# A change to a kernel

A Trainium2 kernel in raw Bass. Each change is traced through the code before it is run; then its result is given, and at the end why.

## The inputs

From the reference program:

~~~python
kernel_name = 'mk_gnn_ffn_d1_gnn_r8_6fe119'
~~~

The reference program's inputs, by name, type and shape:

~~~text
x: float32 [6250, 256]
src: int32 [200000]
dst: int32 [200000]
edge_attr_2: float32 [200000, 2]
L0_gnn_W_forward: float32 [64, 256]
L0_gnn_W_reverse: float32 [64, 256]
L0_gnn_attn_forward: float32 [1, 4, 64]
L0_ffn_gate_w: float32 [256, 16]
L0_ffn_gate_b: float32 [16]
L0_ffn_w1: float32 [16, 256, 512]
L0_ffn_b1: float32 [16, 512]
L0_ffn_w2: float32 [16, 512, 256]
L0_ffn_b2: float32 [16, 256]
L0_ffn_gamma: float32 [256]
L0_ffn_beta: float32 [256]
~~~

## The kernel

This version passes the check below. Parts that the changes do not touch are left out, as marked.

~~~python
from contextlib import ExitStack
import concourse.bass as bass
# ... lines 3 to 8 stand in the diff
ACT = mybir.ActivationFunctionType
AX = mybir.AxisListType
ds = bass.ds
P = 128
N = 6250
D = 256
HD = 64
HEADS = 4
NT = -(-N // P)
NP = NT * P
# ... lines 19 to 21 left out
TRIPLE = 3
PARTS = [0, 3] + list(range(6, NT, 6)) + [NT]
NPART = len(PARTS) - 1
assert all(p % TRIPLE == 0 for p in PARTS[:-1])
MOST = max(b - a for a, b in zip(PARTS, PARTS[1:]))
assert NG * U == NT and NG % 2 == 1
EDGES = 200000
K = 16
CHUNK = K * P
RING = 2
EARLY = 1
EARLY_SETS = 8
NCH = -(-EDGES // (CHUNK * RING)) * RING
NIT = NCH // RING
W = 16
WSH = 4
UPC = 8
# ... lines 39 to 54 stand in the diff
COLS = HD + HEADS
ROW = 2 * COLS
# ... lines 57 to 59 left out
F = 512
KC = D // P
FC = F // P
# ... lines 63 to 65 left out
NJ = (2 * N + E * (P - 1)) // P + 1
# ... lines 67 to 71 left out
SLOTS = E * CAP + P
XROW = D + 3
# ... lines 74 to 78 left out
def after(eng, sem, count):
    if isinstance(count, int) and count <= 0:
        return
    eng.wait_ge(sem, count)
# ... lines 83 to 100 left out
    step(NG - 1, 0, NG // 2)
# ... lines 102 to 108 stand in the diff
    dispatched = nc.dram_tensor("dispatched", (SLOTS, XROW), F32).ap()
    expert_rows = nc.dram_tensor("expert_rows", (2 * NP, D), F32).ap()
    with ExitStack() as whole:
        def tensors(ctx):
            def sb(name, shape, dt=F32):
                return ctx.enter_context(nc.sbuf_tensor(name, shape, dt))
            def ps(name, shape, dt=F32):
                return ctx.enter_context(nc.psum_tensor(name, shape, dt))
            def sem(name):
                return ctx.enter_context(nc.semaphore(name))
            return sb, ps, sem
        sb, _, sem = tensors(whole)
        ident = sb("ident", [P, P])
# ... lines 122 to 128 stand in the diff
        more_turns = sb("more_turns", [1, 1], I32)
        run_end = sb("run_end", [1, E], I32)
        pad_row = sb("pad_row", [P, XROW])
        sent = [sem("rows_sent0"), sem("rows_sent1")]
        shared = sb("shared", [P, max(HEADS * (NP + W), E * FC * D + R5 * KC * F + E * FC + D + E * D)])
# ... lines 134 to 142 left out
        s_x = [sem(f"x_loaded{v}") for v in range(4)]
# ... lines 144 to 148 left out
        with ExitStack() as graph:
            gsb, _, _ = tensors(graph)
            acc = shared[0:MSG, 0:HEADS * (NP + W)].rearrange("p (h n) -> p h n", h=HEADS)
            run_max = gsb("run_max", [P, K, HEADS])
            neg_shift = gsb("neg_shift", [P, 1])
# ... lines 154 to 162 left out
            constants = sem("constants3")
# ... lines 164 to 206 stand in the diff
            dst_i = dst_rel[:, :].bitcast(I32)
            attn_sb = sb("attn_sb", [HD, HEADS])
            w_all = sb("w_all", [P, KC, ROW])
            stats = sb("stats", [P, 2, MOST, 6])
# ... lines 211 to 213 left out
            x_tr = lohi[:, :, :].rearrange("p m n -> p (m n)")[:, 0:3 * 2 * D]\
# ... lines 215 to 229 stand in the diff
            lohi_c = sb("lohi_c", [P, 2, 7])
            row = [lohi[0:1, 0, :], lohi[0:1, 1, :], behind[0:1, :]]
# ... lines 232 to 235 left out
            p_xt = ps("p_xt", [P, 3, 512])
# ... lines 237 to 241 left out
            s_edge = sem("destinations_and_edge_weights_loaded")
            s_w = sem("weights_loaded")
            s_ident = sem("ident_ready")
            s_chain = sem("dve_steps")
            s_eps = sem("eps_ready")
            s_bn = sem("stats_ready")
# ... lines 248 to 253 left out
            s_tabc = [sem("table_tiles_copied_act"), sem("table_tiles_copied_dve")]
# ... lines 255 to 260 stand in the diff
            s_lohi = sem("range_steps")
            s_ten = sem("maxima_columns")
            s_tenc = sem("maxima_reduced")
            s_shift = sem("shift_value")
            s_init = sem("pool_steps")
            s_hot = sem("one_hot_sources_moved")
# ... lines 267 to 275 left out
            def copied(n):
# ... lines 277 to 306 stand in the diff
                a, b = PARTS[i], PARTS[i + 1]
                return dram[a * P:b * P, :].rearrange("(u p) d -> p u d", p=P)
# ... lines 309 to 315 stand in the diff
                                 tr.rearrange("(c p) f -> p c f", p=P)).then_inc(s_w, 16)
                sp.dma_start(attn_sb[:, :], g["attn_t"]).then_inc(s_w, 16)
                for i in range(NPART):
                    after(sp, s_x[i % 4], 16 * (i // 4))
                    load(i)
                    if i == 1:
                        sp.dma_start(hot_key[0:NF // 3, :, :].bitcast(I32),
                                     g["src_hot"].rearrange("(a b) p -> a b p", b=3)).then_inc(s_hot, 16)
# ... lines 324 to 330 stand in the diff
                    sp.dma_start(rows_of(table, i), tab[:, i % 4, 0:PARTS[i + 1] - PARTS[i], :])\
# ... lines 332 to 342 stand in the diff
                pool.wait_ge(s_init, 1)
                pool.affine_select(out=ident[:, :], in_=ident[:, :], compare_op=ALU.not_equal, fill=1.0,
                                   base=0, pattern=[[-1, P]], channel_multiplier=1).then_inc(s_ident, 1)
                pool.memset(ones[:, :], 1.0).then_inc(s_ident, 1)
                pool.iota(iota_w[:, :], pattern=[[1, W]], base=0, channel_multiplier=0,
# ... lines 348 to 355 stand in the diff
                pool.tensor_copy(third[:, 0, :], third[:, 0, :].bitcast(I32)).then_inc(s_init, 1)
                pool.wait_ge(s_init, 4)
                for m in range(2):
                    pool.tensor_scalar(late[m], source, float((m + 1) * GP * P), float(GP * P), ALU.is_ge, ALU.mult)\
                        .then_inc(s_init, 1)
                for m in range(2):
                    pool.tensor_scalar(third[:, m + 1, :], third[:, 0, :], float((m + 1) * GP * P), None, ALU.is_ge)\
                        .then_inc(s_init, 1)
                pool.wait_ge(s_init, 8)
                pool.tensor_tensor(source, source, late[0], ALU.subtract).then_inc(s_init, 1)
                pool.tensor_scalar(third[:, 0, :], third[:, 1, :], -1.0, 1.0, ALU.mult, ALU.add).then_inc(s_init, 1)
# ... lines 367 to 395 stand in the diff
            def _(act):
                def copy(q):
# ... lines 398 to 401 left out
                    act.activation(x_tr[:, q % 3, 0:n, :, :].rearrange("p w c n -> p (w c n)"),
                                   p_xt[:, q % 3, 0:n * D], ACT.Copy).then_inc(s_xtc, 1)
                def table_copy(j):
                    i = part_of[TRIPLE * j]
                    act.wait_ge(s_tab, j + 1)
                    act.wait_ge(s_rstd, i + 1)
# ... lines 408 to 414 stand in the diff
                        last = act.activation(tab[:, i % 4, u, :], p_tab[:, j % 3, m * ROW:(m + 1) * ROW], ACT.Copy,
                                              scale=rstd[:, i % 4, u:u + 1])
                    last.then_inc(s_tabc[0], 1)
                def deviation(i):
                    n = PARTS[i + 1] - PARTS[i]
                    act.wait_ge(s_mv, i + 1)
                    if i >= 4:
                        for copies, m in copied_part(i - 4):
                            act.wait_ge(copies, m)
                    act.activation(rstd[:, i % 4, 0:n], mv[:, i % 3, 0:n, 1], ACT.Sqrt, bias=eps[:, 0:1])\
                       .then_inc(s_sd, 1)
# ... lines 426 to 439 stand in the diff
                for q in range(pairs):
# ... lines 441 to 447 left out
                    if q >= 2 and deviated < NPART and 2 * q >= PARTS[deviated - 1]:
                        deviation(deviated)
# ... lines 450 to 457 stand in the diff
                    deviated += 1
# ... lines 459 to 469 stand in the diff
                for _ in range(16):
                    pe.transpose(p_tab[:, 2, 0:P], ident[:, :], ident[:, :])
# ... lines 472 to 476 left out
                last.then_inc(s_wp, 1)
                def transpose(q):
                    after(pe, s_xtc, q - 2)
                    for t in pair(q):
# ... lines 481 to 487 stand in the diff
                    q, j, m = t // 2, t // TRIPLE, t % TRIPLE
# ... lines 489 to 491 left out
                    if m == 0 and j >= 3:
                        copies, n = copied(j - 2)[0 if by_act(j) else 1]
# ... lines 494 to 542 left out
            def _(dve):
                done = [0]
                def link(ins):
                    done[0] += 1
                    ins.then_inc(s_chain, 1)
                    dve.wait_ge(s_chain, done[0])
# ... lines 549 to 555 stand in the diff
                                           p_a[:, 2 * d * HEADS:2 * (d + 1) * HEADS]
# ... lines 557 to 559 left out
                dve.wait_ge(s_wp, 2)
# ... lines 561 to 564 left out
                def statistics(i, first, last):
                    dve.wait_ge(s_x[i % 4], 16 * (i // 4 + 1))
# ... lines 567 to 573 stand in the diff
                    after(dve, s_sd, i - 2)
# ... lines 575 to 581 left out
                def table_copy(j):
# ... lines 583 to 585 left out
                    dve.wait_ge(s_rstd, i + 1)
# ... lines 587 to 593 stand in the diff
                       .then_inc(s_tabc[1], 1)
                def largest(i):
                    n = PARTS[i + 1] - PARTS[i]
                    for copies, m in copied_part(i):
                        dve.wait_ge(copies, m)
# ... lines 599 to 625 left out
                        largest(i - 1)
# ... lines 627 to 651 stand in the diff
                dve.tensor_reduce(lohi[:, 0, :], by_unit, AX.X, ALU.min).then_inc(s_lohi, 1)
# ... lines 653 to 659 stand in the diff
                    dve.tensor_reduce(lohi_c[0:UB, m, :], of[0:UB, :, :].rearrange("p a (b q) -> p (a b) q", q=P)
                                      [:, 0:7, :], AX.X, op).then_inc(s_lohi, 1)
                dve.wait_ge(s_mp, 2)
                dve.tensor_reduce(ten_max[:, :], p_d[0:10, 0:P], AX.X, ALU.max).then_inc(s_tenc, 1)
# ... lines 664 to 668 left out
                by_chunk = [row[m].rearrange("p (c u) -> p c u", u=UPC) for m in range(3)]
# ... lines 670 to 710 left out
        with ExitStack() as ctx:
            sb, ps, sem = tensors(ctx)
# ... lines 713 to 717 left out
            rel_x = sb("rel_x", [P, K])
# ... lines 719 to 727 stand in the diff
            iota_p = p_dve[:, 0:W]
            rev_p = p_dve[:, W:W + K * HEADS].rearrange("p (k h) -> p k h", k=K)
            group_p = p_dve[:, W + K * HEADS:W + K * HEADS + GP]
            attr_p = p_attr[:, 0:2 * K].rearrange("p (d k) -> p d k", d=2)
            ex_p = p_ex[:, 0:K * HEADS].rearrange("p (k h) -> p k h", k=K)
            turns = sem("pool_turns")
            attr_ready = sem("edge_weights_ready")
# ... lines 735 to 746 left out
            x_hot = sem("extra_hot_ready")
# ... lines 748 to 753 stand in the diff
                loaded = begin(0)
                for s in range(begun, RING):
                    step(s, s, 0, loaded)
                with eng.Fori(1, NIT - 2) as it:
                    loaded = begin(it)
                    for s in range(RING):
                        step(it * RING + s, s, it, loaded)
                for it in range(NIT - 2, NIT):
                    loaded = begin(it)
# ... lines 763 to 768 left out
            def whole(it):
                return isinstance(it, int) and it == NIT - 1
            def all_rows(eng, c, s, it):
                eng.wait_ge(gathered[s], arrived(c, it))
# ... lines 773 to 786 stand in the diff
            def load_own(eng, ap, most):
# ... lines 788 to 797 left out
                return last
# ... lines 799 to 811 stand in the diff
            def _(pool):
                def step(c, s, it, _):
                    pool.wait_ge(index_ready[s], 16 * (it + 1))
# ... lines 815 to 831 left out
                chunks(pool, lambda it: None, step, EARLY)
            @block.scalar
# ... lines 834 to 851 stand in the diff
                chunks(act, lambda it: None, step)
            @block.tensor
            def _(pe):
# ... lines 855 to 885 stand in the diff
                def begin(it):
                    return load_own(dve, extras[:, ds(it * RING, RING)], EXTRA * (MAXWIN + 2))
                def first_of(word):
                    return nc.s_assert_within(word & (EXTRA - 1), 0, NP - 1)
                def add_window(psum, node):
# ... lines 891 to 898 stand in the diff
                                      attr_p[:, 0, :].unsqueeze(2).broadcast_to([P, K, COLS]), ALU.mult)\
                       .then_inc(fwd_part, 1)
                    dve.tensor_tensor(p_part[:, :, :], rows[:, s, :, COLS:COLS + HD],
                                      attr_p[:, 1, :].unsqueeze(2).broadcast_to([P, K, HD]), ALU.mult)\
                       .then_inc(rev_part, 1)
# ... lines 904 to 909 stand in the diff
# ... lines 910 to 915 left out
                    dve.tensor_tensor(raw[:, :, :], rows[:, s, :, HD:COLS], rev_p, ALU.add).then_inc(raw_ready, 1)
# ... lines 917 to 924 stand in the diff
                    dve.tensor_tensor(run_max[:, 0:real, :], run_max[:, 0:real, :], score[:, 0:real, :], ALU.max)\
# ... lines 926 to 932 left out
                    dve.tensor_tensor(
                        hot_ex[:, :, :, :],
                        hot[:, :, :].unsqueeze(2).broadcast_to([P, K, HEADS, W]),
# ... lines 936 to 960 stand in the diff
                        after(dve, added, c * UPC + u)
                        add_window(p_win[0:MSG, u * HEADS * W:(u + 1) * HEADS * W], words[u])\
                            .then_inc(added, 1)
                def extra_windows(c, s, word):
                    with dve.If(word > EXTRA - 1):
                        ahead, = load(dve, before[:, ds(c, 1)], NCH * (MAXWIN + 1))
# ... lines 967 to 995 left out
                dve.sem_inc(hot_built, 2 * HOT)
                dve.tensor_copy(iota_p, iota_w[:, :]).then_inc(s_iota, 1)
                dve.wait_ge(s_ident, 4)
# ... lines 999 to 1006 stand in the diff
        g[n] for n in ("token_rows", "expert_f", "expert_of_tile", "row_of_tile", "more_turns", "run_end",
                       "pad_row", "dispatched"))
    ident, ones, eps, acc, run_max, neg_shift, sent, routed, padded = (
# ... lines 1010 to 1015 left out
    with ExitStack() as ctx:
        brief, ps, sem = tensors(ctx)
        sb = g["node_sb"]
# ... lines 1019 to 1024 left out
        stats = sb("stats3", [P, U, 6])
# ... lines 1026 to 1045 left out
        spare = sb("spare", [P, E * NT + (2 + E) * NJ])
# ... lines 1047 to 1070 left out
        s_chain = sem("dve_steps3")
# ... lines 1072 to 1075 left out
        s_bn = sem("stats_ready3")
# ... lines 1077 to 1470 left out
def stage_experts(nc, tensors, g):
    block = g["block"]
    token_rows, expert_of_tile, row_of_tile, more_turns, expert_f, sent = (
        g[n] for n in ("token_rows", "expert_of_tile", "row_of_tile", "more_turns", "expert_f", "sent"))
    run_end, pad_row = g["run_end"], g["pad_row"]
    ident, eps, dispatched, expert_rows, w2_sb, w2_loaded, routed, padded, returned = (
        g[n] for n in ("ident", "eps", "dispatched", "expert_rows", "w2_sb", "w2_loaded", "routed", "padded",
                       "returned"))
    with ExitStack() as ctx:
        sb, ps, sem = tensors(ctx)
# ... lines 1481 to 1494 left out
        p_x = ps("p_x4", [P, 2, 512])
# ... lines 1496 to 1532 left out
        def load(eng, of, i, first, n, most=E - 1):
# ... lines 1534 to 1590 left out
                    state["row"] = load(sp, row_of_tile, i, AHEAD, 1 if last else R5, E * CAP)
# ... lines 1592 to 1729 left out
            def finish(j, r, e):
                dve.wait_ge(s_y, j + 1)
                dve.tensor_tensor(p_y[:, r % 2, 0:D], p_y[:, r % 2, 0:D], tile_row(b2_sb, e), ALU.add)\
                   .then_inc(s_biased, 1)
                dve.wait_ge(s_biased, j + 1)
                dve.wait_ge(s_weight, 4 * j + 4)
                dve.wait_ge(s_own, j + 1)
                dve.scalar_tensor_tensor(out=ys[:, r, :], in0=p_y[:, r % 2, 0:D], scalar=weight[:, r:r + 1],
                                         in1=own[:, r % 2, :], op0=ALU.mult, op1=ALU.add).then_inc(s_ys, 1)
# ... lines 1739 to 1749 left out
    with ExitStack() as ctx:
        sb, ps, sem = tensors(ctx)
        gamma = sb("gamma", [P, D])
        LOADED, STORED, KEPT, SUMS = 3, 2, 4, 4
# ... lines 1754 to 1763 left out
        stats = sb("stats5", [P, 2, U, 6])
# ... lines 1765 to 1775 left out
        s_bn = sem("stats_ready5")
# ... lines 1777 to 1919 left out
def tile_row(rows, t, at=0, n=D):
# ... lines 1921 to 1923 left out
def kernel(**inputs):
# ... lines 1925 to 1928 left out
    pad = NCH * CHUNK - EDGES
# ... lines 1930 to 1940 stand in the diff
        "w_rev": a["L0_gnn_W_reverse"],
# ... lines 1942 to 1964 left out
~~~

## The check

Each version is built for the chip and then run in the instruction-level simulator with its race detector on. The run must end, and the outputs must be finite and agree with the reference within bounds. A version can fail by a data race, a semaphore race, a deadlock, NaN or inf, wrong values, a read of memory that it has not written, or a refusal by the build. The simulator fills memory that was never written with NaN and refuses most reads of bytes that still belong to an earlier tile.

## Change 1, to the kernel above

~~~diff
--- before.py
+++ after.py
@@ -3,6 +3,7 @@
 from concourse import mybir
 F32 = mybir.dt.float32
 BF16 = mybir.dt.bfloat16
+F32R = mybir.dt.float32r
 I32 = mybir.dt.int32
 U32 = mybir.dt.uint32
 ALU = mybir.AluOpType
@@ -39,16 +40,16 @@
 KU = K // UPC
 NU = NCH * UPC
 UB = NU // 7
-HOT = 2
+FILL = 2
+HOT = 2 * FILL
 NF = HOT * (NIT - 1)
-KG = K - 1
+KG = K - FILL
 K_LAST = -(-(EDGES - (NCH - 1) * CHUNK) // P)
 GP = -(-NT // 3)
 HALF = -(-GP // 2)
 ORDER = list(range(HALF)) + list(range(NT - 2 * GP, GP)) + list(range(HALF, NT - 2 * GP))
-LEAD = 1
 EXTRA = 8192
-assert HOT == RING and EARLY < RING and NF % 3 == 0 and HALF <= NT - 2 * GP and UPC * HEADS * W <= 512
+assert HOT == FILL * RING and FILL == 2 and EARLY < RING and NF % 3 == 0 and HALF <= NT - 2 * GP and UPC * HEADS * W <= 512
 assert K_LAST > EARLY_SETS
 MAXWIN = NP // W
 MSG = HD + 1
@@ -102,7 +103,7 @@
 def unrolled(eng, step):
     for i in range(NG):
         step(i, i % 2, i // 2)
-def build(nc, x, src, src_hot, src_hot_t, dst, attr, w_fwd, w_rev, w_fwd_t, w_rev_t, attn_t, gate_w, gate_b,
+def build(nc, x, edge, src_hot, src_hot_t, dst, attr, w_fwd, w_rev, w_fwd_t, w_rev_t, attn_t, gate_w, gate_b,
           w1, b1, w2, b2, gamma, beta, out):
     table = nc.dram_tensor("node_table", (NP, ROW), F32).ap()
     keys = nc.dram_tensor("hot_keys", (HOT + NF, P), F32).ap()
@@ -122,7 +123,6 @@
         ones = sb("ones", [P, P])
         eps = sb("eps", [P, 1])
         iota_w = sb("iota_w", [P, W])
-        token_rows = sb("token_rows", [P, NT, D])
         expert_f = sb("expert_f", [P, NJ])
         expert_of_tile = sb("expert_of_tile", [1, NJ], I32)
         row_of_tile = sb("row_of_tile", [1, NJ], I32)
@@ -164,43 +164,50 @@
             run_known = sem("run_ends_ready")
             with ExitStack() as nodes:
                 node_sb, _, _ = tensors(nodes)
+                token_rows = node_sb("token_rows", [P, NT, D])
                 xs = node_sb("xs", [P, R5, XROW])
                 stage_nodes(nc, tensors, locals())
                 stage_experts(nc, tensors, locals())
 def stage_edges(nc, tensors, g):
     block = g["block"]
-    x, src, dst, attr, table, dispatched = (g[n] for n in ("x", "src", "dst", "attr", "table", "dispatched"))
-    ident, ones, eps, iota_w, token_rows, acc, run_max, neg_shift = (
-        g[n] for n in ("ident", "ones", "eps", "iota_w", "token_rows", "acc", "run_max", "neg_shift"))
+    x, edge, dst, attr, table, dispatched = (g[n] for n in ("x", "edge", "dst", "attr", "table", "dispatched"))
+    ident, ones, eps, iota_w, acc, run_max, neg_shift = (
+        g[n] for n in ("ident", "ones", "eps", "iota_w", "acc", "run_max", "neg_shift"))
     with ExitStack() as edges:
         esb, _, esem = tensors(edges)
-        attr_all = esb("attr_all", [P, 2, NCH * K])
+        parts = esb("parts", [P, NT, 2, ROW], F32R)
+        assert 2 * ROW >= D
+        x_at = NP + W
+        assert x_at + NT * D <= HEADS * (NP + W)
+        x_rows = g["shared"][:, x_at:x_at + NT * D].rearrange("p (t d) -> p t d", t=NT)
         dst_rel = esb("dst_rel", [P, NCH * K])
         firsts = esb("firsts", [1, NU], I32)
         extras = esb("extras", [1, NCH], I32)
         before = esb("before", [1, NCH], I32)
         behind = esb("behind", [P, NU])
         third = esb("third", [P, 3, NF])
-        key = esb("key", [P, HOT, P])
+        key = esb("key", [P, RING, FILL, P])
+        onehot = esb("onehot", [P, GP, P], F32R)
         group_first = esb("group_first", [P, GP])
-        key_ready = esem("keys_loaded")
+        key_ready = [esem(f"keys_loaded{s}") for s in range(RING)]
         early_rows = esem("early_rows_gathered")
         s_x, hot_rows, keys = (g[n] for n in ("s_x", "hot_rows", "keys"))
-        over_x = token_rows[:, :, :].rearrange("p t d -> p (t d)").bitcast(BF16)
-        parts = over_x[:, 0:NT * 3 * ROW].rearrange("p (t m r) -> p t m r", t=NT, m=3)
-        onehot = over_x[:, NT * 3 * ROW:NT * 3 * ROW + GP * P].rearrange("p (g e) -> p g e", g=GP)
-        assert NT * 3 * ROW + GP * P <= 2 * NT * D and 3 * ROW * 2 <= D * 4
-        index = esb("index", [P, RING, K], I32)
+        sources = 2 * NCH * K
+        assert 9 * P + 2 * D + sources <= NP + W
+        attr_head = g["shared"][:, 9 * P + 2 * D:9 * P + 2 * D + sources].rearrange("p (d c) -> p d c", d=2)
+        zeroed = esem("first_sums_zeroed")
+        x_zeroed = esem("other_sums_zeroed")
+        index = esb("index", [P, RING, 3, K], I32)
         rows = esb("rows", [P, RING, K, ROW])
         chunk_at = 4 * MOST * ROW - EARLY * K * ROW
-        assert EARLY_SETS * ROW <= chunk_at and chunk_at + 5 * NCH <= ((RING - EARLY) * K - 1) * ROW
+        assert EARLY_SETS * ROW <= chunk_at and chunk_at + 5 * NCH <= ((RING - EARLY) * K - FILL) * ROW
         index_ready = [esem(f"index_ready{s}") for s in range(RING)]
         gathered = [esem(f"gathered{s}") for s in range(RING)]
         prepared = esem("edges_prepared")
         def gather(pool, s, ks, done):
             for k in ks:
                 pool.indirect_dma_start(out=rows[:, s, k, :], out_offset=None, in_=table,
-                                        in_offset=bass.IndirectOffsetOnAxis(ap=index[:, s, k:k + 1], axis=0))\
+                                        in_offset=bass.IndirectOffsetOnAxis(ap=index[:, s, 0, k:k + 1], axis=0))\
                     .then_inc(done, 16)
         with ExitStack() as ctx:
             sb, ps, sem = tensors(ctx)
@@ -215,15 +222,10 @@
                 .rearrange("p (v w c n) -> p v w c n", v=3, w=2, c=KC)
             tab = rows[:, :, :, :].rearrange("p s k r -> p (s k r)")[:, 0:4 * MOST * ROW]\
                 .rearrange("p (v u r) -> p v u r", v=4, u=MOST)
-            spare = attr_all[:, :, :].rearrange("p d c -> p (d c)")
+            spare = g["shared"]
             hot_key = spare[:, 0:3 * P].rearrange("p (b e) -> p b e", b=3)
             hot_late = spare[:, 3 * P:9 * P].rearrange("p (m b e) -> p m b e", m=2, b=3)
             w_nat = spare[0:HD, 9 * P:9 * P + 2 * D].rearrange("p (d n) -> p d n", d=2)
-            rest = spare[:, 9 * P:9 * P + 2 * MOST * ROW].rearrange("p (v u r) -> p v u r", v=2, u=MOST)
-            LAST_PART = PARTS[NPART] - PARTS[NPART - 1]
-            rest_end = 9 * P + 2 * MOST * ROW
-            assert rest_end + LAST_PART * ROW <= 2 * NCH * K
-            last_rest = spare[:, rest_end:rest_end + LAST_PART * ROW].rearrange("p (u r) -> p u r", u=LAST_PART)
             tab_max = sb("tab_max", [P, 2, HEADS])
             ten = sb("ten", [P, 10])
             ten_max = sb("ten_max", [10, 1])
@@ -255,6 +257,7 @@
             s_max = sem("table_max_taken")
             s_stored = [sem(f"table_stored{v}") for v in range(4)]
             s_part = sem("table_parts_act")
+            s_low = sem("table_low_parts_dve")
             s_wp = sem("weight_steps_pe")
             s_wd = sem("weight_steps_dve")
             s_mp = sem("ranges_and_maxima_moved")
@@ -277,30 +280,9 @@
                 return (s_tabc[0], n // 3), (s_tabc[1], n - n // 3)
             def copied_part(i):
                 return copied(-(-PARTS[i + 1] // TRIPLE))
-            high_at, mid_at, rest_at, low_at = {}, {}, {}, {}
-            act_steps, pool_steps = 0, 12
-            for i in range(NPART + 2):
-                if i < NPART:
-                    act_steps += 1
-                    high_at[i] = act_steps
-                if i >= 2:
-                    act_steps += 1
-                    mid_at[i - 2] = act_steps
             LATE = NPART - 3
-            for i in range(LATE + 1):
-                if i < LATE:
-                    pool_steps += 1
-                    rest_at[i] = pool_steps
-                if i >= 1:
-                    pool_steps += 1
-                    low_at[i - 1] = pool_steps
-            parts_done = pool_steps
-            late_rest_at = {LATE: 2, LATE + 2: 3, LATE + 1: 4}
-            late_low_at = {LATE: 5, LATE + 1: 6, LATE + 2: 7}
-            tab_left, late_done = 4, 7
-            def rest_of(i):
-                n = PARTS[i + 1] - PARTS[i]
-                return last_rest[:, 0:n, :] if i == NPART - 1 else rest[:, i % 2, 0:n, :]
+            low_at = {i: 13 + i for i in range(LATE)}
+            parts_done, low_late = 12 + LATE, NPART - LATE
             def part_of_parts(i, m):
                 return parts[:, PARTS[i]:PARTS[i + 1], m, :]
             def rows_of(dram, i):
@@ -309,7 +291,7 @@
             @block.sync
             def _(sp):
                 def load(i):
-                    sp.dma_start(token_rows[:, PARTS[i]:PARTS[i + 1], 0:D], rows_of(x, i)).then_inc(s_x[i % 4], 16)
+                    sp.dma_start(x_rows[:, PARTS[i]:PARTS[i + 1], :], rows_of(x, i)).then_inc(s_x[i % 4], 16)
                 for d, (nat, tr) in enumerate(((g["w_fwd"], g["w_fwd_t"]), (g["w_rev"], g["w_rev_t"]))):
                     sp.dma_start(w_nat[:, d, :], nat).then_inc(s_w, 16)
                     sp.dma_start(w_all[:, :, d * COLS:d * COLS + HD],
@@ -324,7 +306,8 @@
                         sp.dma_start(third[:, 0, :].bitcast(I32), g["src_hot_t"]).then_inc(s_hot, 16)
                 sp.dma_start(dst_i[:, :], dst).then_inc(s_edge, 16)
                 for s in range(RING):
-                    sp.dma_start(index[:, s, :], src[s]).then_inc(index_ready[s], 16)
+                    sp.dma_start(index[:, s, :, :], edge[s]).then_inc(index_ready[s], 16)
+                sp.dma_start(attr_head, attr).then_inc(s_edge, 16)
                 for i in range(NPART):
                     for copies, n in copied_part(i):
                         sp.wait_ge(copies, n)
@@ -332,11 +315,6 @@
                       .then_inc(s_stored[i % 4], 16)
                 sp.wait_ge(s_init, 12)
                 sp.dma_start(keys[HOT:HOT + NF, :].rearrange("(a b) p -> a b p", b=3), hot_key[0:NF // 3, :, :]).then_inc(s_hot, 16)
-                sp.wait_ge(s_hot, 48)
-                sp.wait_ge(s_init, parts_done)
-                sp.wait_ge(s_chain, late_done)
-                sp.wait_ge(s_edge, 16)
-                sp.dma_start(attr_all[:, :, :], attr).then_inc(s_edge, 16)
             @block.gpsimd
             def _(pool):
                 pool.memset(ident[:, :], 0.0).then_inc(s_init, 1)
@@ -348,8 +326,12 @@
                           allow_small_or_imprecise_dtypes=True).then_inc(s_ident, 1)
                 pool.iota(group_first[:, :], pattern=[[P, GP]], base=0, channel_multiplier=1,
                           allow_small_or_imprecise_dtypes=True).then_inc(s_ident, 1)
-                pool.memset(acc[:, 1:HEADS, :], 0.0).then_inc(s_init, 1)
+                pool.memset(g["shared"][0:MSG, x_at + NT * D:HEADS * (NP + W)], 0.0).then_inc(s_init, 1)
                 pool.wait_ge(s_hot, 32)
+                def clear_x(i):
+                    for copies, n in copied_part(i):
+                        pool.wait_ge(copies, n)
+                    pool.memset(x_rows[0:MSG, PARTS[i]:PARTS[i + 1], :], 0.0).then_inc(x_zeroed, 1)
                 source = hot_key[0:NF // 3, :, :]
                 late = [hot_late[0:NF // 3, m, :, :] for m in range(2)]
                 pool.tensor_copy(source, source.bitcast(I32)).then_inc(s_init, 1)
@@ -367,29 +349,21 @@
                 pool.wait_ge(s_init, 10)
                 pool.tensor_tensor(source, source, late[1], ALU.subtract).then_inc(s_init, 1)
                 pool.tensor_tensor(third[:, 1, :], third[:, 1, :], third[:, 2, :], ALU.subtract).then_inc(s_init, 1)
-                def low(i):
-                    pool.wait_ge(s_part, mid_at[i])
-                    pool.wait_ge(s_init, rest_at[i])
-                    pool.tensor_tensor(part_of_parts(i, 2), rest_of(i), part_of_parts(i, 1), ALU.subtract)\
-                        .then_inc(s_init, 1)
                 for i in range(LATE):
-                    n = PARTS[i + 1] - PARTS[i]
-                    pool.wait_ge(s_part, high_at[i])
-                    if i >= 2:
-                        pool.wait_ge(s_init, low_at[i - 2])
-                    pool.tensor_tensor(rest_of(i), tab[:, i % 4, 0:n, :], part_of_parts(i, 0),
-                                       ALU.subtract).then_inc(s_init, 1)
-                    if i >= 1:
-                        low(i - 1)
-                low(LATE - 1)
+                    pool.wait_ge(s_part, i + 1)
+                    pool.tensor_tensor(part_of_parts(i, 1), tab[:, i % 4, 0:PARTS[i + 1] - PARTS[i], :],
+                                       part_of_parts(i, 0).bitcast(F32), ALU.subtract).then_inc(s_init, 1)
+                    clear_x(i)
+                for i in range(LATE, NPART):
+                    clear_x(i)
                 for v in range(4):
                     pool.wait_ge(s_stored[v], 16 * ((NPART + 3 - v) // 4))
                 pool.wait_ge(s_max, 2 * NPART)
                 pool.wait_ge(s_init, parts_done)
-                pool.wait_ge(s_chain, tab_left)
-                for s in range(HOT):
+                pool.wait_ge(s_low, low_late)
+                for s in range(RING):
                     pool.wait_ge(index_ready[s], 16)
-                    gather(pool, s, [KG], early_rows)
+                    gather(pool, s, range(KG, K), early_rows)
                 for s in range(EARLY + 1):
                     gather(pool, s, range(KG if s < EARLY else EARLY_SETS), gathered[s])
             @block.scalar
@@ -408,7 +382,7 @@
                     if i >= 4:
                         act.wait_ge(s_stored[i % 4], 16 * (i // 4))
                         act.wait_ge(s_max, 2 * (i - 3))
-                        act.wait_ge(s_init, rest_at[i - 4])
+                        act.wait_ge(s_init, low_at[i - 4])
                     for t in triple(j):
                         u = t - PARTS[i]
                         m = t % TRIPLE
@@ -426,14 +400,8 @@
                 def high(i):
                     for copies, n in copied_part(i):
                         act.wait_ge(copies, n)
-                    act.activation(parts[:, PARTS[i]:PARTS[i + 1], 0, :], tab[:, i % 4, 0:PARTS[i + 1] - PARTS[i], :],
+                    act.activation(part_of_parts(i, 0), tab[:, i % 4, 0:PARTS[i + 1] - PARTS[i], :],
                                    ACT.Copy).then_inc(s_part, 1)
-                def middle(i):
-                    if i < LATE:
-                        act.wait_ge(s_init, rest_at[i])
-                    else:
-                        act.wait_ge(s_chain, late_rest_at[i])
-                    act.activation(part_of_parts(i, 1), rest_of(i), ACT.Copy).then_inc(s_part, 1)
                 act.wait_ge(s_eps, 1)
                 act.activation(ten_max[:, :], eps[0:10, :], ACT.Sqrt, bias=eps[0:10, 0:1])
                 deviated, given, kept = 0, 2, 0
@@ -450,8 +418,6 @@
                         deviated += 1
                     if kept < NPART and 2 * q >= PARTS[kept + 1] + 6:
                         high(kept)
-                        if kept >= 2:
-                            middle(kept - 2)
                         kept += 1
                 while deviated < NPART:
                     deviation(deviated)
@@ -459,11 +425,13 @@
                 while given < triples:
                     table_copy(given)
                     given += 3
-                for i in range(kept, NPART + 2):
-                    if i < NPART:
-                        high(i)
-                    if i >= 2:
-                        middle(i - 2)
+                for i in range(kept, NPART):
+                    high(i)
+                act.wait_ge(s_ten, 3)
+                act.wait_ge(s_wp, 1)
+                act.wait_ge(s_hot, 48)
+                act.activation(acc[:, 0, :], eps[0:MSG, 0:1].broadcast_to([MSG, NP + W]), ACT.Copy, scale=0.0)\
+                   .then_inc(zeroed, 1)
             @block.tensor
             def _(pe):
                 pe.wait_ge(s_ident, 1)
@@ -481,7 +449,7 @@
                         pe.wait_ge(s_x[part_of[t] % 4], 16 * (part_of[t] // 4 + 1))
                         for c in range(KC):
                             at = (t % 2) * D + c * P
-                            last = pe.transpose(p_xt[:, q % 3, at:at + P], token_rows[:, t, c * P:(c + 1) * P],
+                            last = pe.transpose(p_xt[:, q % 3, at:at + P], x_rows[:, t, c * P:(c + 1) * P],
                                                 ident[:, :])
                     last.then_inc(s_xt, 1)
                 def product(t):
@@ -549,7 +517,6 @@
                 dve.memset(eps[:, :], LN_EPS).then_inc(s_eps, 1)
                 dve.memset(run_max[:, :, :], -3.0e38)
                 dve.memset(tab_max[:, :, :], 0.0)
-                dve.memset(acc[:, 0:1, :], 0.0)
                 dve.wait_ge(s_wp, 1)
                 for d in range(2):
                     last = dve.tensor_copy(w_all[:, :, d * COLS + HD:(d + 1) * COLS],
@@ -567,7 +534,7 @@
                     if first == 0:
                         after(dve, s_mv, i - 1)
                     for u in range(first, last):
-                        dve.bn_stats(stats[:, i % 2, u, :], token_rows[:, PARTS[i] + u, :]).then_inc(s_bn, 1)
+                        dve.bn_stats(stats[:, i % 2, u, :], x_rows[:, PARTS[i] + u, :]).then_inc(s_bn, 1)
                 def aggregate(i):
                     n = PARTS[i + 1] - PARTS[i]
                     dve.wait_ge(s_bn, PARTS[i + 1])
@@ -587,7 +554,7 @@
                     if i >= 4:
                         dve.wait_ge(s_stored[i % 4], 16 * (i // 4))
                         dve.wait_ge(s_max, 2 * (i - 3))
-                        dve.wait_ge(s_init, rest_at[i - 4])
+                        dve.wait_ge(s_init, low_at[i - 4])
                     dve.tensor_tensor(tab[:, i % 4, u:u + n, :],
                                       p_tab[:, j % 3, 0:n * ROW].rearrange("p (u r) -> p u r", r=ROW),
                                       rstd[:, i % 4, u:u + n].unsqueeze(2).broadcast_to([P, n, ROW]), ALU.mult)\
@@ -627,25 +594,10 @@
                 largest(NPART - 1)
                 dve.wait_ge(s_max, 2 * NPART)
                 dve.tensor_copy(ten[:, 0:8], tab_max[:, :, :].rearrange("p d h -> p (d h)")).then_inc(s_ten, 1)
-                def late_rest(i):
-                    dve.wait_ge(s_part, high_at[i])
-                    if i < NPART - 1:
-                        dve.wait_ge(s_init, low_at[i - 2])
-                    dve.tensor_tensor(rest_of(i), tab[:, i % 4, 0:PARTS[i + 1] - PARTS[i], :], part_of_parts(i, 0),
-                                      ALU.subtract).then_inc(s_chain, 1)
-                    done[0] += 1
-                    assert done[0] == late_rest_at[i]
-                def late_low(i):
-                    dve.wait_ge(s_part, mid_at[i])
-                    dve.wait_ge(s_chain, late_rest_at[i])
-                    dve.tensor_tensor(part_of_parts(i, 2), rest_of(i), part_of_parts(i, 1), ALU.subtract)\
-                       .then_inc(s_chain, 1)
-                    done[0] += 1
-                    assert done[0] == late_low_at[i]
-                for i in (LATE, LATE + 2, LATE + 1):
-                    late_rest(i)
                 for i in range(LATE, NPART):
-                    late_low(i)
+                    dve.wait_ge(s_part, i + 1)
+                    dve.tensor_tensor(part_of_parts(i, 1), tab[:, i % 4, 0:PARTS[i + 1] - PARTS[i], :],
+                                      part_of_parts(i, 0).bitcast(F32), ALU.subtract).then_inc(s_low, 1)
                 dve.wait_ge(s_tab, triples)
                 dve.wait_ge(s_edge, 16)
                 link(dve.tensor_copy(dst_rel[:, :], dst_i[:, :]))
@@ -653,7 +605,7 @@
                 dve.tensor_reduce(lohi[:, 1, :], by_unit, AX.X, ALU.max).then_inc(s_lohi, 1)
                 dve.wait_ge(s_edge, 32)
                 for d in range(2):
-                    dve.tensor_reduce(ten[:, 8 + d:9 + d], attr_all[:, d, :], AX.X, ALU.max,
+                    dve.tensor_reduce(ten[:, 8 + d:9 + d], attr_head[:, d, :], AX.X, ALU.max,
                                       apply_absolute_value=True).then_inc(s_ten, 1)
                 dve.wait_ge(s_mp, 1)
                 for m, (of, op) in enumerate(((p_xt, ALU.min), (p_tab, ALU.max))):
@@ -719,9 +671,8 @@
             iota_x = sb("iota_x", [P, W])
             p_part = ps("p_part", [P, K, HD])
             p_win = ps("p_win", [P, 512])
-            p_extra = ps("p_extra", [P, 512])
-            p_x = p_extra[:, 0:HEADS * W]
-            p_hot = ps("p_hot", [P, 512])
+            p_hot = ps("p_hot", [P, FILL, 512])
+            p_x = p_hot[:, 0, TRIPLE * ROW:TRIPLE * ROW + HEADS * W]
             p_dve = ps("p_dve", [P, 512])
             p_attr = ps("p_attr", [P, 512])
             p_ex = ps("p_ex", [P, 512])
@@ -748,6 +699,7 @@
             x_summed = sem("extra_window_summed")
             s_iota = sem("iota_in_psum")
             hot_built = sem("one_hot_ready")
+            hot_half = sem("one_hot_first_half_used")
             hot_third = sem("one_hot_rows_first_third")
             hot_kept = sem("one_hot_rows_kept")
             def chunks(eng, begin, step, begun=0):
@@ -773,14 +725,14 @@
                 if isinstance(it, int) and it == 0:
                     eng.wait_ge(early_rows, 16 * HOT)
                 elif not whole(it):
-                    eng.wait_ge(hot_kept, 2 * (fill_of(s, it) + 1))
+                    eng.wait_ge(hot_kept, 2 * (fill_of(s, it) + FILL))
             def fill_of(s, it):
-                return (it - 1) * HOT + s
-            def coming(s, it, ahead):
+                return (it - 1) * HOT + s * FILL
+            def coming(s, it, ahead, j):
                 t, jt = (s + ahead) % RING, it + (s + ahead) // RING
                 if isinstance(jt, int) and not 0 < jt < NIT - 1:
                     return None
-                return fill_of(t, jt), t, jt
+                return fill_of(t, jt) + j, t, jt, j
             def load(eng, ap, most):
                 return nc.values_load_multi_w_load_instructions(
                     ap, engines=[eng.engine], min_val=0, max_val=most)[1]
@@ -799,13 +751,14 @@
             @block.sync
             def _(sp):
                 def step(c, s, it, _):
+                    if not whole(it):
+                        sp.wait_ge(hot_built, 2 * FILL * (c - 1))
+                        sp.dma_start(key[:, s, :, :], keys[ds(c * FILL, FILL), :].partition_broadcast(P))\
+                          .then_inc(key_ready[s], 16)
                     after(sp, gathered[s], 16 * KG * it)
-                    sp.dma_start(index[:, s, :], src[c] if isinstance(c, int)
-                                 else src[ds(c, 1)].rearrange("a p k -> (a p) k")).then_inc(index_ready[s], 16)
-                    if s == 0 and not whole(it):
-                        sp.wait_ge(hot_built, 2 * HOT * it)
-                        sp.dma_start(key[:, :, :], keys[ds(it * HOT, HOT), :].partition_broadcast(P))\
-                          .then_inc(key_ready, 16)
+                    sp.wait_ge(attr_ready, c - RING + 1)
+                    sp.dma_start(index[:, s, :, :], edge[c] if isinstance(c, int)
+                                 else edge[ds(c, 1)].rearrange("a p m k -> (a p) m k")).then_inc(index_ready[s], 16)
                 sp.wait_ge(early_rows, 16 * HOT)
                 chunks(sp, lambda it: None, step, RING)
             @block.gpsimd
@@ -834,18 +787,20 @@
             def _(act):
                 def step(c, s, it, _):
                     after(act, msg_ready, c)
-                    act.activation(attr_p, attr_all[:, :, ds(c * K, K)], ACT.Copy)\
-                       .then_inc(attr_ready, 1)
+                    act.wait_ge(index_ready[s], 16 * (it + 1))
+                    act.activation(attr_p, index[:, s, 1:3, :].bitcast(F32), ACT.Copy).then_inc(attr_ready, 1)
+                    if coming(s, it, 1, 0):
+                        keep_first(c + 1, *coming(s, it, 1, 0))
                     act.wait_ge(score_ready, c + 1)
                     after(act, val_ready, c)
                     act.activation(ex_p, score[:, :, :], ACT.Exp, bias=neg_shift[:, 0:1])\
                        .then_inc(exp_ready, 1)
-                    if coming(s, it, LEAD):
-                        keep_first(c + LEAD, *coming(s, it, LEAD))
-                def keep_first(c, f, s, it):
+                    if coming(s, it, 1, 1):
+                        keep_first(c + 1, *coming(s, it, 1, 1))
+                def keep_first(c, f, s, it, j):
                     act.wait_ge(hot_rows, f + 1)
                     after(act, msg_ready, c - RING + 1)
-                    act.activation(rows[:, s, KG, :], p_hot[:, 0:ROW], ACT.Copy, scale=third[:, 0, ds(f, 1)])\
+                    act.activation(rows[:, s, KG + j, :], p_hot[:, j, 0:ROW], ACT.Copy, scale=third[:, 0, ds(f, 1)])\
                        .then_inc(hot_third, 1)
                 act.wait_ge(prepared, 1)
                 act.wait_ge(s_init, 12)
@@ -855,31 +810,37 @@
                 def begin(it):
                     return load_own(pe, extras[:, ds(it * RING, RING)], EXTRA * (MAXWIN + 2))
                 def step(c, s, it, loaded):
-                    if coming(s, it, LEAD):
-                        fetch(*coming(s, it, LEAD))
+                    if coming(s, it, 1, 1):
+                        fetch(*coming(s, it, 1, 1))
                     pe.wait_ge(msg_ready, c + 1)
                     pe.wait_ge(val_ready, c + 1)
                     after(pe, added, UPC * c)
                     sum_units(pe, p_win[:, :], hot_ex[:, :, :, :], UPC).then_inc(summed, 1)
-                    with pe.If(loaded[s] > EXTRA - 1):
+                    extra_sums(c, loaded[s])
+                    if coming(s, it, 2, 0):
+                        fetch(*coming(s, it, 2, 0))
+                def extra_sums(c, word):
+                    with pe.If(word > EXTRA - 1):
                         ahead, = load(pe, before[:, ds(c, 1)], NCH * (MAXWIN + 1))
-                        with pe.Fori(0, loaded[s] >> 13) as j:
+                        with pe.Fori(0, word >> 13) as j:
                             pe.wait_ge(x_hot, ahead + j + 1)
                             sum_units(pe, p_x, hot_ex[:, :, :, :], 1).then_inc(x_summed, 1)
                         pe.nop()
-                def fetch(f, s, it):
-                    after(pe, hot_kept, 2 * f)
+                def fetch(f, s, it, j):
+                    after(pe, hot_kept, 2 * (f - FILL + 1))
                     for gr in ORDER:
                         if gr in (0, ORDER[HALF]):
                             pe.wait_ge(hot_built, 2 * (HOT + f) + 1 + (gr > 0))
                         width = len(range(gr, NT, GP))
-                        for m in range(3):
-                            last = pe.matmul(p_hot[:, 0:width * ROW], onehot[:, gr, :],
+                        for m in range(2):
+                            last = pe.matmul(p_hot[:, j, 0:width * ROW], onehot[:, gr, :],
                                              parts[:, gr:NT:GP, m, :], start=(gr == 0 and m == 0),
-                                             stop=(gr == ORDER[-1] and m == 2))
+                                             stop=(gr == ORDER[-1] and m == 1))
+                        if gr == HALF - 1:
+                            last.then_inc(hot_half, 1)
                     last.then_inc(hot_rows, 1)
                 pe.wait_ge(s_init, parts_done)
-                pe.wait_ge(s_chain, late_done)
+                pe.wait_ge(s_low, low_late)
                 chunks(pe, begin, step)
             @block.vector
             def _(dve):
@@ -891,8 +852,6 @@
                     to = acc[:, :, ds(node, W)]
                     return dve.tensor_tensor(to, to, psum.rearrange("p (h w) -> p h w", h=HEADS), ALU.add)
                 def step(c, s, it, loaded):
-                    if coming(s, it, LEAD):
-                        build_hot(*coming(s, it, LEAD))
                     all_rows(dve, c, s, it)
                     dve.wait_ge(attr_ready, c + 1)
                     dve.tensor_tensor(rows[:, s, :, 0:COLS], rows[:, s, :, 0:COLS],
@@ -904,6 +863,8 @@
                     dve.tensor_tensor(rev_p, rows[:, s, :, COLS + HD:ROW],
                                       attr_p[:, 1, :].unsqueeze(2).broadcast_to([P, K, HEADS]), ALU.mult)\
                        .then_inc(rev_score, 1)
+                    if coming(s, it, 1, 1):
+                        second_half(*coming(s, it, 1, 1))
                     if isinstance(c, int) and c == 0:
                         dve.wait_ge(s_iota, 1)
                     after(dve, val_ready, c)
@@ -917,8 +878,8 @@
                     dve.wait_ge(raw_ready, c + 1)
                     dve.scalar_tensor_tensor(out=score[:, :, :], in0=raw[:, :, :], scalar=0.2, in1=raw[:, :, :],
                                              op0=ALU.mult, op1=ALU.max).then_inc(score_ready, 1)
-                    if not isinstance(c, int) or c > 0:
-                        finish(c - 1, (s - 1) % RING)
+                    if coming(s, it, 1, 0):
+                        keep_others(*coming(s, it, 1, 0))
                     dve.wait_ge(score_ready, c + 1)
                     after(dve, max_taken, c)
                     real = K_LAST if final(c) else K
@@ -936,25 +897,35 @@
                         ex_p.unsqueeze(3).broadcast_to([P, K, HEADS, W]), ALU.mult)\
                        .then_inc(val_ready, 1)
                     extra_windows(c, s, loaded[s])
-                    if coming(s, it, LEAD):
-                        keep_others(*coming(s, it, LEAD))
-                def build_hot(f, s, it):
-                    dve.wait_ge(key_ready, 16 * it)
+                    if coming(s, it, 1, 1):
+                        keep_others(*coming(s, it, 1, 1))
+                    if coming(s, it, 2, 0):
+                        first_half(*coming(s, it, 2, 0))
+                        second_half(*coming(s, it, 2, 0))
+                    finish(c)
+                    if coming(s, it, 2, 1):
+                        first_half(*coming(s, it, 2, 1))
+                def first_half(f, s, it, j):
+                    dve.wait_ge(key_ready[s], 16 * it)
+                    after(dve, hot_half, f)
+                    build_hot(s, j, 0, HALF)
+                def second_half(f, s, it, j):
                     after(dve, hot_rows, f)
-                    for a, b in ((0, HALF), (HALF, GP)):
-                        dve.tensor_tensor(onehot[:, a:b, :],
-                                          key[:, s, :].unsqueeze(1).broadcast_to([P, b - a, P]),
-                                          group_p[:, a:b].unsqueeze(2).broadcast_to([P, b - a, P]), ALU.is_equal)\
-                           .then_inc(hot_built, 1)
-                def keep_others(f, s, it):
+                    build_hot(s, j, HALF, GP)
+                def build_hot(s, j, a, b):
+                    dve.tensor_tensor(onehot[:, a:b, :],
+                                      key[:, s, j, :].unsqueeze(1).broadcast_to([P, b - a, P]),
+                                      group_p[:, a:b].unsqueeze(2).broadcast_to([P, b - a, P]), ALU.is_equal)\
+                       .then_inc(hot_built, 1)
+                def keep_others(f, s, it, j):
                     dve.wait_ge(hot_third, f + 1)
-                    row = rows[:, s, KG, :]
+                    row = rows[:, s, KG + j, :]
                     for m in range(1, 3):
                         after(dve, hot_kept, 2 * f + m - 1)
-                        dve.scalar_tensor_tensor(out=row, in0=p_hot[:, m * ROW:(m + 1) * ROW],
+                        dve.scalar_tensor_tensor(out=row, in0=p_hot[:, j, m * ROW:(m + 1) * ROW],
                                                  scalar=third[:, m, ds(f, 1)], in1=row, op0=ALU.mult, op1=ALU.add)\
                            .then_inc(hot_kept, 1)
-                def finish(c, s):
+                def finish(c):
                     words = load_own(dve, firsts[:, ds(c * UPC, UPC)], NP - 1)
                     dve.wait_ge(summed, c + 1)
                     for u in range(UPC):
@@ -999,8 +970,9 @@
                 dve.tensor_copy(group_p, group_first[:, :]).then_inc(s_iota, 1)
                 dve.wait_ge(s_iota, 2)
                 dve.wait_ge(s_init, 12)
+                dve.wait_ge(zeroed, 1)
+                dve.wait_ge(x_zeroed, NPART)
                 chunks(dve, begin, step)
-                finish(NCH - 1, RING - 1)
 def stage_nodes(nc, tensors, g):
     block = g["block"]
     token_rows, expert_f, expert_of_tile, row_of_tile, more_turns, run_end, pad_row, dispatched = (
@@ -1930,11 +1902,13 @@
     src = np.pad(a["src"], (0, pad), mode="edge").reshape(NCH, K, P).transpose(0, 2, 1)
     dst = np.pad(a["dst"], (0, pad), constant_values=N).reshape(NCH, K, P).transpose(2, 0, 1)
     attr = np.pad(a["edge_attr_2"], ((0, pad), (0, 0)), mode="edge").reshape(NCH, K, P, 2).transpose(2, 3, 0, 1)
+    by_chunk = np.ascontiguousarray(attr.transpose(2, 0, 1, 3))
+    src_hot = src.reshape(NIT, RING, P, K)[1:, :, :, KG:].transpose(0, 1, 3, 2).reshape(NF, P)
     arrays = {
         "x": np.pad(a["x"], ((0, NP - N), (0, 0))),
-        "src": src,
-        "src_hot": src.reshape(NIT, RING, P, K)[1:, 0:HOT, :, K - 1].reshape(NF, P),
-        "src_hot_t": src.reshape(NIT, RING, P, K)[1:, 0:HOT, :, K - 1].reshape(NF, P).T,
+        "edge": np.concatenate([src[:, :, None, :], by_chunk.view(np.int32)], axis=2),
+        "src_hot": src_hot,
+        "src_hot_t": src_hot.T,
         "dst": dst.reshape(P, NCH * K),
         "attr": attr.reshape(P, 2, NCH * K),
         "w_fwd": a["L0_gnn_W_forward"],
~~~

### Trace

1. The hunks, in order.
 - F32R is added. FILL=2, HOT=4, NF=4·48=192, KG=14. LEAD goes.
 - `src` becomes `edge`. `token_rows` moves to the node scope.
 - `parts` (F32R, 2 terms), `onehot`, `key` and `index` change. `x_rows` and `attr_head` are laid over `shared`. `zeroed`, `x_zeroed` and two `key_ready` semaphores are new.
 - `spare` moves to `shared`; the rest buffers go. `s_low` and a new `low_at` replace the step tables.
 - SP: x goes to `x_rows`; the `attr` load moves up and four waits go.
 - Pool: partial clears, low parts, early gathers of 2 sets per slot.
 - ACT: `middle` goes; zeroing of `acc[:,0,:]` is added. PE and DVE read `x_rows`.
 - DVE: late lows on `s_low`; `attr_head` reduced.
 - Chunk stage: `p_hot` gets 2 banks, `p_x` sits in bank 0, `hot_half` is new, fills are double-buffered, `finish(c)` moves into step c.
 - Host: `edge` and `src_hot` are rebuilt.

2. Constants. NT=49, NP=6272, NCH=98, NIT=49, GP=17, HALF=9, ORDER = 0..8, 15, 16, 9..14. 192%3=0 and HALF<=15. PARTS = 0,3,6,12,...,48,49, so NPART=10 and LATE=7. The asserts hold: 6288+12544=18832<=25152, and 1152+512+3136=4800<=6288.

3. Space. Removed or old: 50176+12544+1024+128+1152=65024 bytes. New: 53312+8704+2048+384+2304=66752. Growth is 1728 bytes and the total cannot be formed. PSUM: `p_part` 2, `p_win` 1, `p_hot` 2, `p_dve`, `p_attr`, `p_ex` 3, which is eight banks.

4. Who zeroes `acc`? Columns 0:6288 come from ACT after `s_ten` 3 (both reductions of `attr_head` done), `s_wp` 1 and `s_hot` 48 (keys store landed, itself behind `s_init` 12). Columns 6288:18832 come from `clear_x(i)` after `copied_part(i)`, whose copies need the products and `rstd`, hence the transposes and bn_stats of that part. The remainder is Pool's memset, `s_init` 2. DVE waits `zeroed`, `x_zeroed` 10 and `s_init` 12 before `chunks`. The ACT source `eps` is finite and written before `s_eps`, so scale 0.0 gives zeros. This closes, apart from PE's use of `w_nat`, whose lines are left out.

5. `s_init` counts: Pool reaches 12 and the low of part i is 13+i. ACT and DVE wait `low_at[i-4]` for i up to 9, so part 5, below LATE. The last three parts go to DVE behind `s_part` i+1 and end `s_low` at 3 = NPART-LATE. The chain has no cycle: `high(i)` waits only for copies.

6. The moved `attr` load. Old order on SP: `sp.wait_ge(s_edge, 16)` and then `sp.dma_start(attr_all[:, :, :], attr).then_inc(s_edge, 16)`. New order: `sp.dma_start(dst_i[:, :], dst).then_inc(s_edge, 16)`, two `index` loads on other semaphores, then `sp.dma_start(attr_head, attr).then_inc(s_edge, 16)`. The removed block held the only printed wait on `s_edge` between the two loads.
 Can both be in flight on one semaphore? Nothing stands between them but two starts, so yes.

7. Who waits on the first 16? DVE: `dve.wait_ge(s_edge, 16)`, then `link(dve.tensor_copy(dst_rel[:, :], dst_i[:, :]))`. The value 16 can come from `dst`, from `attr`, or from a mix of their engines' increments. Does one queue order them? The Trainium skill's DMA page says completion is not FIFO per issuing engine and that two DMAs in flight sharing one semaphore can let a wait pass before the earlier one has landed.
 Does another wait on DVE's path cover `dst`? `s_tab` comes from PE products and concerns x and the weights; `s_max` and `s_part` concern table parts. None of these three is incremented by the `dst` load. The wait at 32 comes later, so it protects `attr_head` but not the copy of `dst_i`. As far as these waits go, the wait at 16 can be met by different increments.

8. Other shared-semaphore loads, as comparison. `s_x[i % 4]` has `after(sp, s_x[i % 4], 16 * (i // 4))` before each reload. `s_hot`'s two loads are awaited together at 32 and the third is issued behind `s_init` 12. `key_ready[s]`: at c=4 SP waits `hot_built` 12, which is 8 plus both halves of fills 0 and 1, built after DVE met `key_ready[0]` 16, so no two key loads of a slot overlap. `index_ready[s]`: the reload is behind `gathered` 224·it and `attr_ready` c-1. These are ordered.

9. Fill pipeline, by hand. DVE step 0 builds fill 0 fully (ahead 2, j=0, needs `key_ready[0]` 16) and the first half of fill 1 once `hot_half` is 1. PE step 0 fetches fill 0 after the sums. Step 1: PE fetches fill 1 once DVE's `second_half(1)` saw `hot_rows` 1; `keep_first` and `keep_others` of fill 0 run meanwhile from bank 0, and fill 1 goes to bank 1. Fetch f waits `hot_kept` 2(f-1), so fill f-2, the last in its bank, is taken. A middle trip, c=50: the fills of chunk 51 have f=4·24+2=98 and 99, and key rows 2·51=102=HOT+98 match. In the last trip, chunks 96 and 97 lie in it=48, and `coming` returns None. No cycle appears.

10. `p_x` in bank 0, columns 408:472, fits 512. `extra_sums(c)` starts after `val_ready` c+1, which follows DVE's `keep_others` of j=0 in program order and on the semaphore chain, so bank 0's fill has been consumed. The next fetch into bank 0 waits `hot_built` for a build that DVE issues after `extra_windows`. No bank meeting is seen.

11. Data: `edge` has shape (98, 128, 3, 16); `index[:, s, 1:3, :].bitcast(F32)` gives [P,2,16], matching `attr_p`. `src_hot` orders it, s, set, matching `fill_of`+j. The two-term F32R split leaves only a small residual.

12. Weighing. Space, zeroing, fill order and the banks close on their quoted lines. What remains is step 7: with the `s_edge` wait dropped, the wait for `dst` may be satisfiable by the `attr` load. It does not depend on input or timing, and it sits before the chunk loop. The forecast is a semaphore race on `s_edge`; the read of `dst_i` behind it would be the consequence. Some chance remains that the detector orders loads of one queue.

Verdict before the run: it fails with a semaphore race (chance of passing: 17 in 100).

### Result

The version failed with a data race.

~~~text
RaceCondition: Single-core race (core 0)
READ(hot_keys) without proper synchronization with prior op WRITE(hot_keys) that updates one_hot_sources_moved to 48, but this READ only waited on one_hot_sources_moved >= 32. Both are SDMA packets (numbered per (queue, engine) ring, over the whole run, in the order their producers registered them): prior is packets on HWDGE queue of SP (qSPDynamicHW) engines 0,1,2,3,4,5,6,7,8,9,10,11,12,13,14,15 (#31 on engine 0); current is packets on HWDGE queue of SP (qSPDynamicHW) engines 0,1,2,3,4,5,6,7,8,9,10,11,12,13,14,15 (#32 on engine 0): the two DMAs spray these bytes over their engines differently [cut]
Prior Instruction I-110 :  SP DMACopy wait:S[pool_steps]>=12 out=[dt.float32@hot_keys_set+512:[[384, 64], [1, 384]]] in=[dt.float32@shared_set:[[25152, 64], [1, 384]]] queue=qSPDynamicHW mode=Copy oob_is_err=True cce_op=AluOpType.bypass single_packet=False ant_dge_precooked=False  update:S[one_hot_sources_moved]+=16
Current Instruction I-1239 :  SP DMACopy out=[dt.float32@key_set:[[512, 128], [1, 256]], R64[SP_bcreg0_lo:SP_bcreg0_hi]] in=[dt.float32@hot_keys_set:R[SP_tmp_1237][[0, 128], [1, 256]], R64[SP_bcreg0_lo:SP_bcreg0_hi]] queue=qSPDynamicHW mode=Copy oob_is_err=True cce_op=AluOpType.bypass single_packet=False ant_dge_precooked=True  update:S[keys_loaded0]+=16
~~~

## Trying a fix

Prior I-110 is SP's store into `keys[HOT:HOT + NF, :]`, the third increment of `s_hot` (48). Current I-1239 is the chunk loop's read of `keys[ds(c * FILL, FILL), :]` into `key`; at c=2 it starts at row 4 = HOT, the first stored row. The 32 covers only the two source loads. The change deleted `sp.wait_ge(s_hot, 48)` with the old `attr_all` load; ACT's new wait for 48 does not bring SP there through `early_rows` or `hot_built` 4. The message, cut after the spraying remark, reports different spreads over engines, so the queue orders nothing. SP needs the completed store before its first read of the stored keys, at c=2: restore that wait behind the store. The same deletion took `sp.wait_ge(s_edge, 16)`, leaving `dst` and `attr` in flight on one semaphore; restore it before `attr_head`.

~~~diff
--- before.py
+++ after.py
@@ -308,4 +308,5 @@
                 for s in range(RING):
                     sp.dma_start(index[:, s, :, :], edge[s]).then_inc(index_ready[s], 16)
+                sp.wait_ge(s_edge, 16)
                 sp.dma_start(attr_head, attr).then_inc(s_edge, 16)
                 for i in range(NPART):
@@ -316,4 +317,5 @@
                 sp.wait_ge(s_init, 12)
                 sp.dma_start(keys[HOT:HOT + NF, :].rearrange("(a b) p -> a b p", b=3), hot_key[0:NF // 3, :, :]).then_inc(s_hot, 16)
+                sp.wait_ge(s_hot, 48)
             @block.gpsimd
             def _(pool):
~~~

The three `s_hot` transfers sum to 48, so SP cannot issue a key read before the store lands. The `dst` load needs nothing that SP issues later, so its wait for 16 ends, and `attr` then adds the second 16. Neither wait closes a cycle, and no space is added. The remaining risk is a fault in the new fill pipeline, the overlaid memory or a left-out line, which the early stop hid. Passing is somewhat likelier than failing. Chance of passing: 66 in 100.

The patched version passed the check.

The run bears out the `s_hot` wait as a cure; the patched version was not run on a chip. The `s_edge` hunk was not tested alone: it orders `dst` before `attr` and gives up their overlap. "so the queue orders nothing" blames the spreads, but even within one ring a read is not ordered behind an earlier write. A wait for 48 by Pool before its early gathers would also reach SP, through `early_rows`.

## Why change 1 failed

The deciding rule, from the Trainium skill's DMA page: sharing a queue does not order a DMA behind an earlier one that writes its source; a wait for that earlier one's full completion semaphore does. Before the change SP's own wait stood between store and reads. A chip lacks the order too and could load stale keys; not run.

The trace in hindsight. Step 6 quoted the removed block only for its `s_edge` wait and passed over `sp.wait_ge(s_hot, 48)` beside it. Step 8 then wrote of `s_hot` that "the third is issued behind `s_init` 12" and closed with "These are ordered", without asking who reads `keys`. Step 9 named `key_ready[0]` 16, which shows that the key load has ended, not that it read the stored keys. `dve.sem_inc(hot_built, 2 * HOT)` gives 8 before DVE waits for `zeroed`, and the load at c=2 asks for only 4, so it does not wait for the store; step 8 began at c=4.

Step 12 forecast a semaphore race on `s_edge`; the failing run reported the race on `hot_keys` instead. The patched version separates the two `s_edge` loads, so its pass does not show whether the checker would have refused their sharing. The DMA page describes a hazard of two DMAs in flight on one semaphore; that it does harm in this kernel is not shown.

To carry over. When a change deletes waits, list every one and, for each DMA it covered, find each later use of the bytes which that DMA reads or writes, and follow that user's remaining waits, its first trips included, counting any initial semaphore increment.
